# A change to a kernel

A Trainium2 kernel in raw Bass. Each change is traced through the code before it is run; then its result is given, and at the end why.

## The inputs

The reference program's inputs, by name, type and shape:

~~~text
L0_attn_inputs: float32 [2, 2048, 1024]
L0_attn_conv_w: float32 [3, 1024, 768]
L0_attn_conv_b: float32 [768]
L0_attn_wq: float32 [256, 16, 64]
L0_attn_bq: float32 [16, 64]
L0_attn_wk: float32 [256, 16, 64]
L0_attn_bk: float32 [16, 64]
L0_attn_wv: float32 [256, 16, 64]
L0_attn_bv: float32 [16, 64]
L0_attn_wo: float32 [16, 64, 256]
L0_attn_bo: float32 [256]
L0_attn_proj_w: float32 [256, 1024]
L0_attn_proj_b: float32 [1024]
L0_ffn_W_base: float32 [1024, 1024]
L0_ffn_b_base: float32 [1024]
L0_ffn_W_gate: float32 [8, 1024]
L0_ffn_W_thr: float32 [1, 1024]
L0_ffn_b_thr: float32 [1]
L0_ffn_A: float32 [8, 16, 1024]
L0_ffn_B: float32 [8, 1024, 16]
~~~

## The kernel

This version passes the check below. Parts that the changes do not touch are left out, as marked.

~~~python
from contextlib import ExitStack
import numpy as np
import concourse.bass as bass
from concourse import mybir
F32 = mybir.dt.float32
F32R = mybir.dt.float32r
ALU = mybir.AluOpType
ACT = mybir.ActivationFunctionType
AX_X = mybir.AxisListType.X
P = 128
BATCH, SEQ, DM = 2, 2048, 1024
TOK = BATCH * SEQ
TAPS = 3
WB = 256
HEADS, DH = 16, 64
HE = HEADS * DH
EXPERTS, RANK = 8, 16
ER = EXPERTS * RANK
ST = 512
NST = TOK // ST
ST_SEQ = SEQ // ST
BLK = ST // P
NBLK = TOK // P
CC = DM // P
CF = 3 * WB // P
KC = WB // P
HP = HEADS // 2
WIN = ST + TAPS - 1
XS = 4
WCOLS = DM + ER + EXPERTS + 2
GATE0 = DM + ER
BANKS = ((0, 512), (512, 896), (896, WCOLS))
SWEEPS = 2
UNITS = SWEEPS * NST
SF = CF // SWEEPS
# ... lines 36 to 42 left out
MAX_THRESHOLD, SCALING = 1.0 / 8.0, 2.0
HI, LO = 0, 1
PASSES = ((HI, HI), (HI, LO), (LO, HI))
class AttentionStart:
    V, Q, K = (4, 6), (0, 2), (2, 4)
    WV, WQ, WK, WO = range(4)
    NW = KC * HE
    def __init__(self, ctx, nc):
        def sb(name, shape, dt):
            return ctx.enter_context(nc.sbuf_tensor(name, shape, dt))
        def sem(name):
            return ctx.enter_context(nc.semaphore(name))
        NW, TILE = self.NW, CF * ST
        self.arena = sb("weights", [P, ARENA], F32R)
        self.stage = sb("weight_stage", [P, NW], F32)
        self.craw = sb("conv_tile", [P, CF, ST], F32)
        self.mask = sb("causal_mask", [P, P], F32)
        self.ident = sb("identity", [P, P], F32)
        self.bq, self.bk = sb("q_bias", [P, HP], F32), sb("k_bias", [P, HP], F32)
        self.bv, self.bo = sb("v_bias_rows", [P, HE], F32), sb("o_bias", [P, KC], F32)
        self.start = [2 * NW * n for n in range(3)] + [6 * NW + 2 * TILE]
        self.w = [self.arena[:, a:a + 2 * NW].rearrange("p (i n) -> p i n", i=2) for a in self.start]
        self.cs = self.arena[:, 6 * NW:6 * NW + 2 * TILE].rearrange("p (i f n) -> p i f n", i=2, f=CF)
        self.bias_loaded = sem("attn_bias_loaded")
        self.stage_loaded = sem("weight_stage_loaded")
        self.wq_loaded = sem("wq_loaded")
        self.w_hi, self.w_lo = sem("attn_w_hi"), sem("attn_w_lo")
        self.zeroed, self.masks = sem("attn_zeroed"), sem("attn_masks")
        self.c_loaded = sem("conv_tile_loaded")
        self.c_hi, self.c_lo = sem("conv_tile_hi"), sem("conv_tile_lo")
        self.conv_stored = sem("conv_stored")
def conv_phase(nc, xT, conv_w, conv_b, convT, attn, attn_w, q_bias, k_bias, v_bias, o_bias):
    COLS = SF * P
    PAIRS = ST // 2
    LAST_UNIT = UNITS - 1
    with ExitStack() as ctx:
        def sb(name, shape, dt):
            return ctx.enter_context(nc.sbuf_tensor(name, shape, dt))
        def sem(name):
            return ctx.enter_context(nc.semaphore(name))
        w = attn.arena[:].rearrange("p (c i k n) -> p c i k n", c=CC, i=2, k=PROD)
        wraw = sb("conv_w_raw", [P, 2, TAPS, COLS], F32)
        wq_raw = wraw[:].rearrange("p i k n -> p (i k n)")[:, 0:attn.NW]
# ... lines 86 to 88 left out
        xraw = sb("x_raw", [P, XS, 2, PAIRS + 1], F32)
        xmix = sb("x_mixed", [P, 2, PROD, PAIRS], F32)
        xs = sb("x_split", [P, XS, 2, PROD, PAIRS], F32R)
        mid = sb("conv_mid", [P, SF, 2, PAIRS], F32)
        midmix = sb("conv_mid_mixed", [P, SF, 2, PAIRS], F32)
        out = sb("conv_out", [P, SF, ST], F32)
        bias = sb("conv_bias", [P, CF], F32)
        acc = [[ctx.enter_context(nc.psum_tensor(f"conv_acc{f}{i}", [P, 2, PAIRS], F32)) for i in range(2)]
               for f in range(SF)]
        bias_loaded = sem("conv_bias_loaded")
        w_loaded = [sem(f"conv_w_loaded{i}") for i in range(2)]
        w_half, w_sum, w_mix = sem("conv_w_halved"), sem("conv_w_summed"), sem("conv_w_mixed")
        w_hi, w_lo = sem("conv_w_hi"), sem("conv_w_lo")
        x_loaded = [sem(f"x_loaded{i}") for i in range(XS)]
# ... lines 103 to 107 left out
        stored = attn.conv_stored
# ... lines 109 to 120 left out
        block = ctx.enter_context(nc.Block())
        @block.sync
        def _(sp):
            def unit(t, sweep, u):
                for c in range(CC):
                    if c >= XS or not (isinstance(u, int) and u == 0):
                        sp.wait_ge(x_mix, CC * u + c - XS + 1)
                    sp.dma_start(xraw[:, c % XS, :, :], xT[t, c]).then_inc(x_loaded[c % XS], 16)
                    if sweep is not None:
                        n = CC * sweep + c
                        if n >= 2:
                            sp.wait_ge(w_lo, 2 * (n - 1))
                        sp.dma_start(wraw[:, n % 2, :, :], conv_w[sweep, c]).then_inc(w_loaded[n % 2], 16)
                    if c == CC - 1 and not (isinstance(u, int) and u == 0):
                        store(u - 1)
            def store(u):
                sp.wait_ge(out_ready, SF * u + SF)
                sp.dma_start(convT[u], out[:]).then_inc(stored, 16)
            sp.dma_start(bias[:], conv_b).then_inc(bias_loaded, 16)
            for sweep in range(SWEEPS):
                unit(0, sweep, NST * sweep)
                with sp.Fori(1, NST - 1) as t:
                    unit(t, None, NST * sweep + t)
                if sweep == SWEEPS - 1:
                    sp.dma_start(attn.stage[:], attn_w[attn.WV]).then_inc(attn.stage_loaded, 16)
                    sp.wait_ge(w_lo, 2 * SWEEPS * CC)
                    sp.dma_start(wq_raw, attn_w[attn.WQ]).then_inc(attn.wq_loaded, 16)
                    sp.wait_ge(stored, 16 * (NST + 1))
                    for i in range(SWEEPS):
                        sp.dma_start(attn.craw[:, i * SF:(i + 1) * SF, :], convT[i * NST]).then_inc(attn.c_loaded, 16)
                    for b, src in ((attn.bq, q_bias), (attn.bk, k_bias), (attn.bv, v_bias.partition_broadcast(P)),
                                   (attn.bo, o_bias)):
                        sp.dma_start(b[:], src).then_inc(attn.bias_loaded, 16)
                unit(NST - 1, None, NST * sweep + NST - 1)
            for n, before in ((attn.WK, attn.WV), (attn.WO, attn.WK)):
                sp.wait_ge(attn.w_lo, before + 1)
                sp.dma_start(attn.stage[:], attn_w[n]).then_inc(attn.stage_loaded, 16)
            store(LAST_UNIT)
        @block.gpsimd
        def _(pool):
            nc.gpsimd.memset(attn.mask[:], 0.0).then_inc(attn.zeroed, 1)
            nc.gpsimd.memset(attn.ident[:], 0.0).then_inc(attn.zeroed, 1)
            for n in range(SWEEPS * CC):
                pool.wait_ge(w_half, n + 1)
                nc.gpsimd.tensor_tensor(wsum[:], whalf[:, 0, :], whalf[:, 2, :], ALU.add).then_inc(w_sum, 1)
                pool.wait_ge(w_sum, n + 1)
                if n > 0:
                    pool.wait_ge(w_lo, 2 * n)
                nc.gpsimd.tensor_tensor(wmix[:, 0, :], wsum[:], whalf[:, 1, :], ALU.add).then_inc(w_mix, 1)
                nc.gpsimd.tensor_tensor(wmix[:, 1, :], wsum[:], whalf[:, 1, :], ALU.subtract).then_inc(w_mix, 1)
            pool.wait_ge(attn.zeroed, 2)
            nc.gpsimd.affine_select(out=attn.mask[:], in_=attn.mask[:], compare_op=ALU.is_ge, fill=MASKED, base=0,
                                    pattern=[[-1, P]], channel_multiplier=1).then_inc(attn.masks, 1)
            nc.gpsimd.affine_select(out=attn.ident[:], in_=attn.ident[:], compare_op=ALU.not_equal, fill=1.0, base=0,
                                    pattern=[[-1, P]], channel_multiplier=1).then_inc(attn.masks, 1)
# ... lines 176 to 303 left out
        def _(pe):
            def unit(u, sweep):
                for c in range(CC):
                    if sweep is not None:
                        pe.wait_ge(w_lo, 2 * (CC * sweep + c + 1))
                    pe.wait_ge(x_lo, CC * u + c + 1)
                    for f in range(SF):
                        if c == 0 and not (isinstance(u, int) and u == 0):
                            pe.wait_ge(out_ready, SF * (u - 1) + f + 1)
                        for k in range(PROD):
                            for i, (a, b) in enumerate(PASSES):
                                last = nc.tensor.matmul(acc[f][k // 2][:, k % 2, :], w[:, c, a, k, f * P:(f + 1) * P],
                                                        xs[:, c % XS, b, k, :],
                                                        start=(c == 0 and k % 2 == 0 and i == 0),
                                                        stop=(c == CC - 1 and k % 2 == 1 and i == 2),
                                                        skip_group_check=True)
                        if c == CC - 1:
                            last.then_inc(acc_done, 1)
                    if c < CC - 1:
                        last.then_inc(x_used, 1)
            for sweep in range(SWEEPS):
# ... lines 325 to 331 stand in the diff
            return ctx.enter_context(nc.sbuf_tensor(name, shape, dt))
        def psum(name):
            return ctx.enter_context(nc.psum_tensor(name, [P, ST], F32))
        def sem(name):
            return ctx.enter_context(nc.semaphore(name))
        w, cs, craw = attn.w, attn.cs, attn.craw
        mask, ident = attn.mask, attn.ident
        bq, bk, bv, bo = attn.bq, attn.bk, attn.bv, attn.bo
# ... lines 340 to 347 stand in the diff
        inv = sb("prob_inv_sum", [P, 2, 2 * BLK], F32)
        oT = sb("heads_out", [P, 2, 2, ST], F32R)
        probsT = sb("probs_T", [P, 2, ST], F32)
        y = sb("attn_out", [P, KC, ST], F32)
        ps_qt, ps_kt = psum("ps_q_and_probsT0"), psum("ps_k_and_probsT1")
        ps_s = [psum("ps_scores0"), psum("ps_scores1")]
        ps_o, ps_v = psum("ps_heads_out"), psum("ps_v")
        ps_y = [psum("ps_out0"), psum("ps_out1")]
        def wqkv(n, part, kc, cols):
            return w[n][:, part, :].rearrange("p (k n) -> p k n", k=KC)[:, kc, cols]
        def wo(part, s, cols):
            return w[attn.WO][:, part, :].rearrange("p (k n) -> p k n", k=HP)[:, s, cols]
        w_hi, w_lo = attn.w_hi, attn.w_lo
        c_loaded, c_hi, c_lo = attn.c_loaded, attn.c_hi, attn.c_lo
        v_done, v_ready = sem("v_done"), sem("v_ready")
        qk_done, q_ready, k_ready = sem("qk_done"), sem("q_ready"), sem("k_ready")
        s_done = sem("scores_done")
        scores_seen = sem("scores_seen")
        masked = sem("scores_masked")
        ntop_ready = sem("neg_max_ready")
# ... lines 368 to 374 stand in the diff
        def pair(t, s):
            return HP * t + s
        def exists(t, s):
            return not isinstance(t, int) or 0 <= pair(t, s) < PAIRS
        def tiles(eng, tile):
            tile(0)
# ... lines 381 to 386 stand in the diff
        def _(sp):
            def load_conv(t):
                sp.wait_ge(c_lo, 3 * t)
                for sweep in range(2):
                    part = slice(sweep * CF // 2, (sweep + 1) * CF // 2)
                    sp.dma_start(craw[:, part, :], convT[t + sweep * NST]).then_inc(c_loaded, 16)
            def store(t):
                sp.wait_ge(y_ready, KC * t + KC)
                sp.dma_start(yT[t], y[:]).then_inc(stored, 16)
            sp.wait_ge(attn.conv_stored, 16 * UNITS)
            load_conv(1)
# ... lines 398 to 406 stand in the diff
                for a, b in parts:
                    nc.scalar.activation(cs[:, HI, a:b, :], craw[:, a:b, :], ACT.Copy).then_inc(c_hi, 1)
            def q_out(g, s):
                act.wait_ge(qk_done, 2 * g + 1)
                nc.scalar.activation(qT[:, s % 2, :], ps_qt[:], ACT.Identity, bias=bq[:, s:s + 1]).then_inc(q_ready, 1)
            def exp(g, s):
# ... lines 413 to 419 stand in the diff
            def probsT_out(g):
                act.wait_ge(t_done, 2 * g + 1)
                nc.scalar.activation(probsT[:, 0, :], ps_qt[:], ACT.Copy).then_inc(t0_ready, 1)
            def heads_out(g, s):
                act.wait_ge(o_done, g + 1)
                nc.scalar.activation(oT[:, s % 2, HI, :], ps_o[:], ACT.Copy).then_inc(o_hi, 1)
            def out(t, first):
                if not first:
                    act.wait_ge(stored, 16 * t)
# ... lines 429 to 440 stand in the diff
                        act.wait_ge(qk_done, 2 * pair(t, HP))
                        split([Q, K])
                    if exists(t, s + 1):
                        exp(pair(t, s + 1), s + 1)
# ... lines 445 to 452 stand in the diff
            act.wait_ge(attn.stage_loaded, 48)
            nc.scalar.activation(w[attn.WO][:, HI, :], attn.stage[:], ACT.Copy).then_inc(w_hi, 1)
# ... lines 455 to 460 stand in the diff
            def split(t, parts):
                for n, (a, b) in parts:
                    dve.wait_ge(c_hi, 3 * t + n + 1)
                    nc.vector.tensor_tensor(cs[:, LO, a:b, :], craw[:, a:b, :], cs[:, HI, a:b, :].bitcast(F32),
                                            ALU.subtract).then_inc(c_lo, 1)
            def v_out(n, b, cols):
                dve.wait_ge(v_done, n + 1)
                nc.vector.tensor_tensor(v[:, b, cols], ps_v[:], bv[:, cols], ALU.add).then_inc(v_ready, 1)
            def k_out(g, s):
                dve.wait_ge(qk_done, 2 * g + 2)
                nc.vector.tensor_scalar(kT[:, s % 2, :], ps_kt[:], bk[:, s:s + 1], None, ALU.add).then_inc(k_ready, 1)
            def mask_max(g, s):
                for j in range(2):
                    dve.wait_ge(s_done, 2 * g + j + 1)
                    dve.sem_inc(scores_seen, 1)
                    heads = slice(j * BLK, (j + 1) * BLK)
# ... lines 477 to 483 stand in the diff
                    nc.vector.tensor_scalar(ntop[:, s % 2, heads], top[:, s % 2, heads], -SCORE_SCALE, None,
                                            ALU.mult).then_inc(ntop_ready, 1)
            def normalize(g, s):
# ... lines 487 to 489 left out
                nc.vector.tensor_tensor(probs[:, s % 2, :, :], probs[:, s % 2, :, :],
                                        inv[:, s % 2, :].unsqueeze(2).broadcast_to([P, 2 * BLK, P]),
                                        ALU.mult).then_inc(normed, 1)
            def probsT_out(g):
                dve.wait_ge(t_done, 2 * g + 2)
                nc.vector.tensor_copy(probsT[:, 1, :], ps_kt[:]).then_inc(t1_ready, 1)
            def heads_out(g, s):
# ... lines 497 to 502 stand in the diff
                    if s == V_SPLIT and exists(t, HP):
                        split(t + 1, [(0, V)])
                    if exists(t, s + 2):
                        k_out(pair(t, s + 2), (s + 2) % HP)
                    if s == QK_SPLIT and exists(t, HP):
                        split(t + 1, [(1, Q), (2, K)])
                    if exists(t, s + 1):
                        mask_max(pair(t, s + 1), s + 1)
                    probsT_out(pair(t, s))
                    if s < BLK or exists(t, HP):
# ... lines 513 to 518 stand in the diff
            v_out(1, 1, slice(0, ST))
            k_out(1, 1)
            dve.wait_ge(attn.masks, 2)
            mask_max(0, 0)
            for b in range(2, BLK):
                v_out(b, b, slice(0, ST))
            dve.wait_ge(w_hi, attn.WO + 1)
            nc.vector.tensor_tensor(w[attn.WO][:, LO, :], attn.stage[:], w[attn.WO][:, HI, :].bitcast(F32),
# ... lines 527 to 532 stand in the diff
                if not (isinstance(n, int) and n == 0):
                    pe.wait_ge(v_ready, n)
                i = 0
                for kc in range(KC):
                    for a, c in PASSES:
                        last = nc.tensor.matmul(ps_v[:], cs[:, a, V[0] + kc, b * P:(b + 1) * P], wqkv(attn.WV, c, kc, cols),
                                                start=(i == 0), stop=(i == 5))
                        i += 1
                last.then_inc(v_done, 1)
            def project_qk(g, s, copied=None, count=0):
                for n, (weight, part, out) in enumerate(((attn.WQ, Q, ps_qt), (attn.WK, K, ps_kt))):
# ... lines 544 to 546 left out
                    for kc in range(KC):
                        for a, c in PASSES:
                            last = nc.tensor.matmul(out[:], wqkv(weight, a, kc, slice(s * P, (s + 1) * P)),
# ... lines 550 to 552 left out
            def make_scores(g, s, first):
# ... lines 554 to 557 left out
                for j in range(2):
                    rows = slice(j * DH, (j + 1) * DH)
                    for b in range(BLK):
                        cols = slice(b * P, (b + 1) * P)
                        last = nc.tensor.matmul(ps_s[j][:, cols], qT[rows, s % 2, cols], kT[rows, s % 2, cols],
# ... lines 563 to 585 left out
            def add_out(t, g, s, first):
# ... lines 587 to 589 left out
                for m in range(KC):
                    for i, (a, c) in enumerate(PASSES):
                        last = nc.tensor.matmul(ps_y[m][:], wo(a, s, slice(m * P, (m + 1) * P)), oT[:, s % 2, c, :],
# ... lines 593 to 618 left out
            pe.wait_ge(w_lo, attn.WK + 1)
            pe.wait_ge(c_lo, 3)
            project_v(0, 0, slice(0, ST))
            project_qk(0, 0)
            project_v(1, 1, slice(0, ST))
            project_qk(1, 1, (q_ready, k_ready), 1)
            make_scores(0, 0, True)
            for b in range(2, BLK):
                project_v(b, b, slice(0, ST))
            pe.wait_ge(attn.masks, 2)
            tiles(pe, tile)
# ... lines 630 to 636 stand in the diff
        def psum(name):
# ... lines 638 to 653 stand in the diff
        res = sb("residual_sum", [P, 2, DM], F32)
        ot = sb("out_tile", [P, 2, DM], F32)
# ... lines 656 to 667 left out
        hw = sb("h_weighted", [P, ER], F32)
        hT = sb("h_weighted_T", [P, 2, P], F32R)
# ... lines 670 to 683 stand in the diff
        var_ready = [sem(f"ln{k + 1}_var_ready") for k in range(2)]
        rstd_ready = [sem(f"ln{k + 1}_rstd_ready") for k in range(2)]
# ... lines 686 to 694 left out
        out_ready = sem("out_ready")
# ... lines 696 to 705 stand in the diff
            with eng.Fori(1, NBLK // 2 - 2) as m:
# ... lines 707 to 710 left out
        def last(n, d):
# ... lines 712 to 742 stand in the diff
                sp.wait_ge(stored[par], 16 * (NBLK // 2))
        @block.gpsimd
        def _(pool):
            def add_proj_b(i, par):
                pool.wait_ge(x_loaded[par], 8 * (i - par) + 16)
                nc.gpsimd.tensor_tensor(xt[:, par, :], xt[:, par, :], pb[:], ALU.add).then_inc(xb_ready, 1)
            def add_base_b(i, par, reuse):
# ... lines 750 to 752 left out
                nc.gpsimd.tensor_tensor(x1b[:, par, :], x1[:, par, :], bb[:], ALU.add).then_inc(x1b_ready, 1)
# ... lines 754 to 759 left out
            def window(i, par, n):
                if not last(n, 1):
                    inverse_root(i + 1, 0)
                if not last(n, 2):
                    add_proj_b(i + 2, par)
                if n != 0:
                    inverse_root(i - 1, 1)
                if not last(n, 1):
# ... lines 768 to 770 left out
            nc.gpsimd.memset(eps[:], EPS).then_inc(id_zeroed, 1)
# ... lines 772 to 790 stand in the diff
                nc.scalar.activation(ge[:], hg[:, ER:ER + EXPERTS], ACT.Exp, bias=ngm[:, 0:1],
                                     accum_out=den[:, 0:1]).then_inc(ge_ready, 1)
                nc.scalar.activation(den[:, 1:2], hg[:, ER + EXPERTS:ER + EXPERTS + 1], ACT.Exp, scale=-1.0,
                                     bias=bt[:, 1:2]).then_inc(ge_ready, 1)
            def split_hT(i, par):
                act.wait_ge(hT_done, i + 1)
                nc.scalar.activation(hT[:, HI, :], ps_f[par][2][:, HT0:HT0 + P], ACT.Copy).then_inc(hT_hi, 1)
            def split_xT(i):
                for h in range(2):
                    act.wait_ge(xT_done, 2 * i + h + 1)
# ... lines 801 to 819 stand in the diff
            windows(act, window)
        @block.vector
        def _(dve):
            def layernorm(i, k, src, dst, step, ready):
                base = LN_STEPS * i
                for h in range(2):
                    nc.vector.bn_stats(stats[:, k, h, :], src[:, h * ST:(h + 1) * ST]).then_inc(step, 1)
# ... lines 827 to 833 left out
            def first_norm(i, par, reuse):
                dve.wait_ge(xb_ready, i + 1)
                for h in range(2):
                    dve.wait_ge(proj_done, 2 * i + h + 1)
                    cols = slice(h * ST, (h + 1) * ST)
# ... lines 839 to 844 left out
            def second_norm(i, par, reuse):
                dve.wait_ge(x1b_ready, i + 1)
                dve.wait_ge(base_done, i + 1)
                for n, (a, b) in enumerate(BANKS):
                    b = min(b, DM)
                    nc.vector.tensor_tensor(res[:, 1, a:b], ps_f[par][n][:, 0:b - a], x1b[:, par, a:b],
                                            ALU.add).then_inc(res2_ready, 1)
                dve.wait_ge(res2_ready, 3 * i + 3)
# ... lines 853 to 859 stand in the diff
            def gate(i, par):
                base = GATE_STEPS * i
                dve.wait_ge(gate_done, i + 1)
                nc.vector.tensor_copy(hg[:], ps_f[par][2][:, P:LAST]).then_inc(hg_ready, 1)
# ... lines 864 to 866 left out
                nc.vector.tensor_scalar(den[:, 1:2], den[:, 1:2], 1.0, 1.0 / MAX_THRESHOLD, ALU.add,
                                        ALU.mult).then_inc(gate_step, 1)
# ... lines 869 to 883 left out
                nc.vector.scalar_tensor_tensor(
# ... lines 885 to 887 left out
                    op0=ALU.mult, op1=ALU.mult).then_inc(hw_ready, 1)
            def split_hT(i, par):
                dve.wait_ge(hT_hi, i + 1)
                nc.vector.tensor_tensor(hT[:, LO, :], ps_f[par][2][:, HT0:HT0 + P], hT[:, HI, :].bitcast(F32),
                                        ALU.subtract).then_inc(hT_lo, 1)
            def split_xT(i):
                for h in range(2):
                    dve.wait_ge(xT_hi, 2 * i + h + 1)
                    part = slice(4 * h, 4 * h + 4)
                    nc.vector.tensor_tensor(x1T[:, LO, part, :], ps_a[h][:].rearrange("p (c n) -> p c n", c=4),
                                            x1T[:, HI, part, :].bitcast(F32), ALU.subtract).then_inc(xT_lo, 1)
            def window(i, par, n):
# ... lines 900 to 923 stand in the diff
            second_norm(NBLK - 1, 1, True)
        @block.tensor
        def _(pe):
            def project(i, par, first):
                pe.wait_ge(y_lo, i + 1)
                if not first:
                    pe.wait_ge(xT_lo, 2 * i)
                for h in range(2):
# ... lines 932 to 938 stand in the diff
            def transpose_x1(i, par):
                pe.wait_ge(x1_ready, i + 1)
                for h in range(2):
                    for c in range(4):
                        mm = nc.tensor.transpose(ps_a[h][:, c * P:(c + 1) * P],
                                                 x1[:, par, (4 * h + c) * P:(4 * h + c + 1) * P], ident[:])
                    mm.then_inc(xT_done, 1)
            def base(i, par, reuse):
                pe.wait_ge(xT_lo, 2 * i + 2)
                if reuse:
                    pe.wait_ge(res2_ready, 3 * (i - 1))
                for n in (2, 0, 1):
# ... lines 951 to 957 stand in the diff
                        mm.then_inc(gate_done, 1)
            def transpose_h(i, par):
                pe.wait_ge(hw_ready, i + 1)
                nc.tensor.matmul(ps_f[par][2][:, HT0:HT0 + P], hw[:], ident[:], is_transpose=True, start=False,
                                 stop=True, skip_group_check=True).then_inc(hT_done, 1)
            def experts(i, par):
                pe.wait_ge(hT_lo, i + 1)
                for n, (a0, b0) in enumerate(BANKS):
                    b0 = min(b0, DM)
                    for k, (a, b) in enumerate(PASSES):
                        mm = nc.tensor.matmul(ps_f[par][n][:, 0:b0 - a0], hT[:, a, :], wb[:, b, a0:b0],
                                              start=False, stop=(k == 2), skip_group_check=True)
                mm.then_inc(base_done, 1)
            def window(i, par, n):
                base(i, par, n is None or n >= 2)
                transpose_h(i, par)
                if not last(n, 1):
                    transpose_x1(i + 1, 1 - par)
# ... lines 976 to 987 stand in the diff
    yT = nc.dram_tensor("yT_scratch", [P, KC, TOK], F32).ap()
    with ExitStack() as ctx:
# ... lines 990 to 998 stand in the diff
    def __getitem__(self, t):
        return self.ap[:, :, bass.ds(t * self.width, self.width)]
def kernel(**inputs):
# ... lines 1002 to 1005 left out
    padded = np.zeros((BATCH, DM, SEQ + TAPS - 1), x.dtype)
# ... lines 1007 to 1014 left out
    ffn_w = np.concatenate([a["L0_ffn_W_base"], a["L0_ffn_A"].reshape(ER, DM), a["L0_ffn_W_gate"],
# ... lines 1016 to 1035 left out
    ins = {k: nc.dram_tensor(f"in_{k}", v.shape, mybir.dt.from_np(v.dtype), kind="ExternalInput").ap() for k, v in arrays.items()}
# ... lines 1037 to 1040 left out
~~~

## The check

Each version is built for the chip and then run in the instruction-level simulator with its race detector on. The run must end, and the outputs must be finite and agree with the reference within bounds. A version can fail by a data race, a semaphore race, a deadlock, NaN or inf, wrong values, a read of memory that it has not written, or a refusal by the build. The simulator fills memory that was never written with NaN and refuses most reads of bytes that still belong to an earlier tile.

## Change 1, to the kernel above

~~~diff
--- before.py
+++ after.py
@@ -325,7 +325,41 @@
                 unit(NST * sweep, sweep)
                 with pe.Fori(NST * sweep + 1, NST * (sweep + 1)) as u:
                     unit(u, None)
-def attention_phase(nc, convT, attn, yT):
+class FfnStart:
+    EARLY = 2
+    def __init__(self, ctx, nc, attn, proj_w, ffn_w, lora_b):
+        def sb(name, shape, dt):
+            return ctx.enter_context(nc.sbuf_tensor(name, shape, dt))
+        def sem(name):
+            return ctx.enter_context(nc.semaphore(name))
+        def parts(a, n):
+            return attn.arena[:, a:a + 2 * n].rearrange("p (i n) -> p i n", i=2)
+        early = sb("ffn_weights", [P, self.EARLY, 2, WCOLS], F32R)
+        wq = attn.start[attn.WQ]
+        self.wp = [parts(attn.start[attn.WV] + 2 * DM * k, DM) for k in range(KC)]
+        self.wf = [early[:, k, :, :] for k in range(self.EARLY)]
+        self.wf += [parts(wq + 2 * WCOLS * k, WCOLS) for k in range(CC - self.EARLY)]
+        self.wb = parts(attn.start[attn.WO] + 2 * attn.NW, DM)
+        self.stage = [attn.stage, sb("weight_stage1", [P, WCOLS], F32)]
+        f = [(ffn_w[k], self.wf[k], WCOLS) for k in range(CC)]
+        p = [(proj_w[k], self.wp[k], DM) for k in range(KC)]
+        self.B_NUMBER = self.EARLY
+        self.weights = f[:self.EARLY] + [(lora_b, self.wb, DM)] + p + f[self.EARLY:]
+        self.AFTER_V, self.AFTER_QK = self.EARLY + 1, self.EARLY + 1 + KC
+        raw = attn.craw[:].rearrange("p f n -> p (f n)")
+        self.xt = raw[:, 0:2 * DM].rearrange("p (i n) -> p i n", i=2)
+        self.yr = raw[:, 2 * DM:2 * DM + 2 * KC * P].rearrange("p (i k n) -> p i k n", i=2, k=KC)
+        self.ys = sb("y_split", [P, 2, 2, KC, P], F32R)
+        self.pb = sb("proj_b_rows", [P, DM], F32)
+        self.w_loaded = [sem(f"ffn_w_loaded{i}") for i in range(2)]
+        self.w_hi, self.w_lo = sem("ffn_w_hi"), sem("ffn_w_lo")
+        self.pb_loaded = sem("proj_b_loaded")
+        self.x_loaded = [sem(f"x_tile_loaded{i}") for i in range(2)]
+        self.y_loaded = [sem(f"y_loaded{i}") for i in range(2)]
+        self.xb_ready = sem("x_plus_bias_ready")
+        self.y_hi, self.y_lo = sem("y_hi"), sem("y_lo")
+        self.attn_stored = sem("attn_out_stored")
+def attention_phase(nc, convT, attn, yT, ffn, x, y_blocks, proj_b):
     PAIRS = NST * HP
     with ExitStack() as ctx:
         def sb(name, shape, dt):
@@ -340,8 +374,7 @@
         v = sb("v_heads", [P, BLK, HE], F32)
         qT = sb("q_pair", [P, 2, ST], F32)
         kT = sb("k_pair", [P, 2, ST], F32)
-        scores = sb("scores", [P, 2, 2 * BLK, P], F32)
-        probs = sb("probs", [P, 2, 2 * BLK, P], F32)
+        probs = sb("scores_and_probs", [P, 2, 2 * BLK, P], F32)
         top = sb("score_max", [P, 2, 2 * BLK], F32)
         ntop = sb("score_neg_max", [P, 2, 2 * BLK], F32)
         total = sb("prob_sum", [P, 2, 2 * BLK], F32)
@@ -368,7 +401,7 @@
         exps, inv_ready, normed = sem("exps"), sem("inv_sum_ready"), sem("probs_normed")
         t_done, t0_ready, t1_ready = sem("probsT_done"), sem("probsT0_ready"), sem("probsT1_ready")
         o_done, o_hi, o_lo = sem("heads_out_done"), sem("heads_out_hi"), sem("heads_out_lo")
-        y_done, y_ready, stored = sem("attn_out_done"), sem("attn_out_ready"), sem("attn_out_stored")
+        y_done, y_ready, stored = sem("attn_out_done"), sem("attn_out_ready"), ffn.attn_stored
         block = ctx.enter_context(nc.Block())
         V, Q, K = attn.V, attn.Q, attn.K
         V_SPLIT, QK_SPLIT = 4, 5
@@ -381,6 +414,10 @@
             with eng.Fori(1, NST - 1) as t:
                 tile(t)
             tile(NST - 1)
+        def is_last(t):
+            return isinstance(t, int) and t == NST - 1
+        FFN_STEPS = ((0,), (1,), (2,), (), (3,), (4, 5), (6, 7), (8, 9))
+        Y_STEP = 3
         def v_group(t, s):
             return pair(t, s) + BLK, s % BLK, slice(ST, 2 * ST) if s < BLK else slice(0, ST)
         @block.sync
@@ -398,9 +435,25 @@
             with sp.Fori(1, NST - 1) as t:
                 store(t - 1)
                 load_conv(t + 1)
-            store(NST - 2)
+            sp.wait_ge(c_lo, 3 * NST)
+            sp.wait_ge(stored, 16)
+            for i in range(2):
+                sp.dma_start(ffn.yr[:, i, :, :], y_blocks[i]).then_inc(ffn.y_loaded[i], 16)
+                sp.dma_start(ffn.xt[:, i, :], x[i]).then_inc(ffn.x_loaded[i], 16)
+            sp.dma_start(ffn.pb[:], proj_b.partition_broadcast(P)).then_inc(ffn.pb_loaded, 16)
+            for n, (src, _, cols) in enumerate(ffn.weights):
+                if n == ffn.AFTER_V:
+                    store(NST - 2)
+                if n >= 2:
+                    sp.wait_ge(ffn.w_lo, n - 1)
+                sp.dma_start(ffn.stage[n % 2][:, 0:cols], src).then_inc(ffn.w_loaded[n % 2], 16)
             store(NST - 1)
-            sp.wait_ge(stored, 16 * NST)
+        @block.gpsimd
+        def _(pool):
+            pool.wait_ge(ffn.pb_loaded, 16)
+            for i in range(2):
+                pool.wait_ge(ffn.x_loaded[i], 16)
+                nc.gpsimd.tensor_tensor(ffn.xt[:, i, :], ffn.xt[:, i, :], ffn.pb[:], ALU.add).then_inc(ffn.xb_ready, 1)
         @block.scalar
         def _(act):
             def split(parts):
@@ -413,7 +466,7 @@
                 for j in range(2):
                     act.wait_ge(ntop_ready, 2 * g + j + 1)
                     for i in range(j * BLK, (j + 1) * BLK):
-                        last = nc.scalar.activation(probs[:, s % 2, i, :], scores[:, s % 2, i, :], ACT.Exp,
+                        last = nc.scalar.activation(probs[:, s % 2, i, :], probs[:, s % 2, i, :], ACT.Exp,
                                                     bias=ntop[:, s % 2, i:i + 1], scale=SCORE_SCALE,
                                                     accum_out=total[:, s % 2, i:i + 1])
                 last.then_inc(exps, 1)
@@ -429,12 +482,27 @@
                 for m in range(KC):
                     act.wait_ge(y_done, KC * t + m + 1)
                     nc.scalar.activation(y[:, m, :], ps_y[m][:], ACT.Identity, bias=bo[:, m:m + 1]).then_inc(y_ready, 1)
+            def split_ffn(n):
+                _, dst, cols = ffn.weights[n]
+                act.wait_ge(ffn.w_loaded[n % 2], 16 * (n // 2 + 1))
+                if n >= ffn.AFTER_V:
+                    act.wait_ge(v_done, PAIRS)
+                if n >= ffn.AFTER_QK:
+                    act.wait_ge(qk_done, 2 * PAIRS)
+                nc.scalar.activation(dst[:, HI, :], ffn.stage[n % 2][:, 0:cols], ACT.Copy,
+                                     scale=SCALING if n == ffn.B_NUMBER else 1.0).then_inc(ffn.w_hi, 1)
+            def split_y():
+                for i in range(2):
+                    act.wait_ge(ffn.y_loaded[i], 16)
+                    nc.scalar.activation(ffn.ys[:, i, HI, :, :], ffn.yr[:, i, :, :], ACT.Copy).then_inc(ffn.y_hi, 1)
             def tile(t):
                 for s in range(HP):
                     if s == V_SPLIT and exists(t, HP):
                         act.wait_ge(c_loaded, 32 * (t + 2))
                         act.wait_ge(v_done, pair(t, s) + BLK)
                         split([V])
+                    if s == 2 and exists(t, -1):
+                        out(t - 1, isinstance(t, int) and t == 1)
                     if exists(t, s + 2):
                         q_out(pair(t, s + 2), (s + 2) % HP)
                     if s == QK_SPLIT and exists(t, HP):
@@ -445,8 +513,11 @@
                     probsT_out(pair(t, s))
                     if exists(t, s - 1):
                         heads_out(pair(t, s - 1), s - 1)
-                    if s == 2 and exists(t, -1):
-                        out(t - 1, isinstance(t, int) and t == 1)
+                    if is_last(t):
+                        for n in FFN_STEPS[s]:
+                            split_ffn(n)
+                        if s == Y_STEP:
+                            split_y()
             act.wait_ge(attn.bias_loaded, 64)
             q_out(0, 0)
             q_out(1, 1)
@@ -455,6 +526,7 @@
             exp(0, 0)
             tiles(act, tile)
             heads_out(PAIRS - 1, HP - 1)
+            split_ffn(len(ffn.weights) - 1)
             out(NST - 1, False)
         @block.vector
         def _(dve):
@@ -477,7 +549,7 @@
                     for b in range(BLK):
                         i = j * BLK + b
                         last = nc.vector.tensor_tensor_reduce(
-                            out=scores[:, s % 2, i, :], in0=ps_s[j][:, b * P:(b + 1) * P], in1=mask[:], scale=1.0,
+                            out=probs[:, s % 2, i, :], in0=ps_s[j][:, b * P:(b + 1) * P], in1=mask[:], scale=1.0,
                             scalar=LOWEST, op0=ALU.add, op1=ALU.max, accum_out=top[:, s % 2, i:i + 1])
                     last.then_inc(masked, 1)
                     dve.wait_ge(masked, 2 * g + j + 1)
@@ -497,6 +569,20 @@
                 dve.wait_ge(o_hi, g + 1)
                 nc.vector.tensor_tensor(oT[:, s % 2, LO, :], ps_o[:], oT[:, s % 2, HI, :].bitcast(F32),
                                         ALU.subtract).then_inc(o_lo, 1)
+            def split_ffn(n):
+                _, dst, cols = ffn.weights[n]
+                raw, hi, lo = ffn.stage[n % 2][:, 0:cols], dst[:, HI, :].bitcast(F32), dst[:, LO, :]
+                dve.wait_ge(ffn.w_hi, n + 1)
+                if n == ffn.B_NUMBER:
+                    nc.vector.scalar_tensor_tensor(out=lo, in0=raw, scalar=SCALING, in1=hi, op0=ALU.mult,
+                                                   op1=ALU.subtract).then_inc(ffn.w_lo, 1)
+                else:
+                    nc.vector.tensor_tensor(lo, raw, hi, ALU.subtract).then_inc(ffn.w_lo, 1)
+            def split_y():
+                for i in range(2):
+                    dve.wait_ge(ffn.y_hi, i + 1)
+                    nc.vector.tensor_tensor(ffn.ys[:, i, LO, :, :], ffn.yr[:, i, :, :],
+                                            ffn.ys[:, i, HI, :, :].bitcast(F32), ALU.subtract).then_inc(ffn.y_lo, 1)
             def tile(t):
                 for s in range(HP):
                     normalize(pair(t, s), s)
@@ -513,6 +599,11 @@
                         v_out(*v_group(t, s))
                     if exists(t, s - 1):
                         heads_out(pair(t, s - 1), s - 1)
+                    if is_last(t):
+                        for n in FFN_STEPS[s]:
+                            split_ffn(n)
+                        if s == Y_STEP:
+                            split_y()
             dve.wait_ge(attn.bias_loaded, 64)
             v_out(0, 0, slice(0, ST))
             k_out(0, 0)
@@ -527,6 +618,7 @@
                                     ALU.subtract).then_inc(w_lo, 1)
             tiles(dve, tile)
             heads_out(PAIRS - 1, HP - 1)
+            split_ffn(len(ffn.weights) - 1)
         @block.tensor
         def _(pe):
             def project_v(n, b, cols):
@@ -630,7 +722,7 @@
             weigh_v(PAIRS - 1, HP - 1, pair(NST, 0), False)
             for g in (PAIRS - 2, PAIRS - 1):
                 add_out(NST - 1, g, g % HP, False)
-def ffn_phase(nc, x, yT, proj_w, proj_b, ffn_w, lora_b, b_base, b_thr, out):
+def ffn_phase(nc, x, yT, ffn, b_base, b_thr, out):
     with ExitStack() as ctx:
         def sb(name, shape, dt):
             return ctx.enter_context(nc.sbuf_tensor(name, shape, dt))
@@ -638,16 +730,11 @@
             return ctx.enter_context(nc.psum_tensor(name, [P, ST], F32))
         def sem(name):
             return ctx.enter_context(nc.semaphore(name))
-        wp = sb("proj_weights", [P, KC, 2, DM], F32R)
-        wf = sb("ffn_weights", [P, CC, 2, WCOLS], F32R)
-        wb = sb("lora_b_weights", [P, 2, DM], F32R)
-        wraw = sb("ffn_w_raw", [P, 2, WCOLS], F32)
-        pb, bb = sb("proj_b_rows", [P, DM], F32), sb("base_b_rows", [P, DM], F32)
+        wp, wf, wb = ffn.wp, ffn.wf, ffn.wb
+        pb, bb = ffn.pb, sb("base_b_rows", [P, DM], F32)
         bt = sb("thr_b", [P, 2], F32)
         ident = sb("identity2", [P, P], F32)
-        xt = sb("x_tile", [P, 2, DM], F32)
-        yr = sb("y_raw", [P, 2, KC, P], F32)
-        ys = sb("y_split", [P, 2, 2, KC, P], F32R)
+        xt, yr, ys = ffn.xt, ffn.yr, ffn.ys
         x1 = sb("x1", [P, 2, DM], F32)
         x1b = sb("x1_plus_bias", [P, 2, DM], F32)
         x1T = sb("x1_T", [P, 2, CC, P], F32R)
@@ -670,14 +757,10 @@
         ps_a = [psum("ps_a0"), psum("ps_a1")]
         ps_f = [[psum(f"ps_f{i}{n}") for n in range(3)] for i in range(2)]
         HT0 = LAST
-        w_loaded = [sem(f"ffn_w_loaded{i}") for i in range(2)]
-        w_hi, w_lo = sem("ffn_w_hi"), sem("ffn_w_lo")
         bias_loaded, bt_ready = sem("ffn_bias_loaded"), sem("thr_b_negated")
         id_zeroed, id_ready = sem("identity_zeroed"), sem("identity_ready")
-        x_loaded = [sem(f"x_tile_loaded{i}") for i in range(2)]
-        y_loaded = [sem(f"y_loaded{i}") for i in range(2)]
-        xb_ready = sem("x_plus_bias_ready")
-        y_hi, y_lo = sem("y_hi"), sem("y_lo")
+        x_loaded, y_loaded = ffn.x_loaded, ffn.y_loaded
+        xb_ready, y_hi, y_lo = ffn.xb_ready, ffn.y_hi, ffn.y_lo
         proj_done = sem("proj_done")
         res1_ready, res2_ready = sem("res1_ready"), sem("res2_ready")
         ln1_step, ln2_step = sem("ln1_step"), sem("ln2_step")
@@ -696,10 +779,6 @@
         stored = [sem(f"out_stored{i}") for i in range(2)]
         block = ctx.enter_context(nc.Block())
         LN_STEPS, GATE_STEPS = 3, 7
-        weights = [(proj_w[k], wp[:, k, :, :], DM) for k in range(KC)]
-        weights += [(ffn_w[k], wf[:, k, :, :], WCOLS) for k in range(CC)]
-        weights += [(lora_b, wb[:], DM)]
-        NWT = len(weights)
         def windows(eng, window):
             for i in range(2):
                 window(i, i, i)
@@ -712,31 +791,23 @@
             return n is not None and n + d >= NBLK
         @block.sync
         def _(sp):
-            def load(i, par, reuse):
-                if reuse:
-                    sp.wait_ge(res1_ready, 2 * i - 2)
+            def load(i, par):
+                sp.wait_ge(res1_ready, 2 * i - 2)
                 sp.dma_start(xt[:, par, :], x[i]).then_inc(x_loaded[par], 16)
-                if reuse:
-                    sp.wait_ge(y_lo, i - 1)
+                sp.wait_ge(y_lo, i - 1)
                 sp.dma_start(yr[:, par, :, :], yT[i]).then_inc(y_loaded[par], 16)
             def store(i, par):
                 sp.wait_ge(out_ready, i + 1)
                 sp.dma_start(out[i], ot[:, par, :]).then_inc(stored[par], 16)
             def window(i, par, n):
                 if not last(n, 3):
-                    load(i + 3, 1 - par, True)
+                    load(i + 3, 1 - par)
                 if n != 0:
                     store(i - 1, 1 - par)
-            for n, (src, _, cols) in enumerate(weights):
-                if n >= 2:
-                    sp.wait_ge(w_lo, n - 1)
-                sp.dma_start(wraw[:, n % 2, 0:cols], src).then_inc(w_loaded[n % 2], 16)
-                if n < 2:
-                    load(n, n, False)
-                if n == 1:
-                    for b, src in ((pb[:], proj_b), (bb[:], b_base), (bt[:, 0:1], b_thr)):
-                        sp.dma_start(b, src.partition_broadcast(P)).then_inc(bias_loaded, 16)
-            load(2, 0, True)
+            for b, src in ((bb[:], b_base), (bt[:, 0:1], b_thr)):
+                sp.dma_start(b, src.partition_broadcast(P)).then_inc(bias_loaded, 16)
+            sp.wait_ge(ffn.attn_stored, 16 * NST)
+            load(2, 0)
             windows(sp, window)
             store(NBLK - 1, 1)
             for par in range(2):
@@ -772,19 +843,16 @@
             pool.wait_ge(id_zeroed, 3)
             nc.gpsimd.affine_select(out=ident[:], in_=ident[:], compare_op=ALU.not_equal, fill=1.0, base=0,
                                     pattern=[[-1, P]], channel_multiplier=1).then_inc(id_ready, 1)
-            pool.wait_ge(bias_loaded, 48)
-            add_proj_b(0, 0)
-            add_proj_b(1, 1)
             inverse_root(0, 0)
+            pool.wait_ge(bias_loaded, 32)
             add_base_b(0, 0, False)
             windows(pool, window)
             inverse_root(NBLK - 1, 1)
         @block.scalar
         def _(act):
-            def split_y(i, par, reuse):
+            def split_y(i, par):
                 act.wait_ge(y_loaded[par], 8 * (i - par) + 16)
-                if reuse:
-                    act.wait_ge(proj_done, 2 * (i - 1))
+                act.wait_ge(proj_done, 2 * (i - 1))
                 nc.scalar.activation(ys[:, par, HI, :, :], yr[:, par, :, :], ACT.Copy).then_inc(y_hi, 1)
             def gate_exps(i):
                 act.wait_ge(ngm_ready, i + 1)
@@ -801,19 +869,12 @@
                     nc.scalar.activation(x1T[:, HI, 4 * h:4 * h + 4, :], ps_a[h][:], ACT.Copy).then_inc(xT_hi, 1)
             def window(i, par, n):
                 if not last(n, 2):
-                    split_y(i + 2, par, True)
+                    split_y(i + 2, par)
                 gate_exps(i)
                 split_hT(i, par)
                 if not last(n, 1):
                     split_xT(i + 1)
-            for n, (_, w, cols) in enumerate(weights):
-                act.wait_ge(w_loaded[n % 2], 16 * (n // 2 + 1))
-                nc.scalar.activation(w[:, HI, :], wraw[:, n % 2, 0:cols], ACT.Copy,
-                                     scale=SCALING if n == NWT - 1 else 1.0).then_inc(w_hi, 1)
-                if n == 1:
-                    split_y(0, 0, False)
-                    split_y(1, 1, False)
-            act.wait_ge(bias_loaded, 48)
+            act.wait_ge(bias_loaded, 32)
             nc.scalar.mul(bt[:, 1:2], bt[:, 0:1], -1.0).then_inc(bt_ready, 1)
             act.wait_ge(bt_ready, 1)
             split_xT(0)
@@ -853,7 +914,7 @@
                 if reuse:
                     dve.wait_ge(stored[par], 8 * (i - par))
                 layernorm(i, 1, res[:, 1, :], ot[:, par, :], ln2_step, out_ready)
-            def split_y(i, par, reuse):
+            def split_y(i, par):
                 dve.wait_ge(y_hi, i + 1)
                 nc.vector.tensor_tensor(ys[:, par, LO, :, :], yr[:, par, :, :], ys[:, par, HI, :, :].bitcast(F32),
                                         ALU.subtract).then_inc(y_lo, 1)
@@ -900,24 +961,13 @@
                 if not last(n, 1):
                     first_norm(i + 1, 1 - par, n != 0)
                 if not last(n, 2):
-                    split_y(i + 2, par, True)
+                    split_y(i + 2, par)
                 gate(i, par)
                 if n != 0:
                     second_norm(i - 1, 1 - par, n is None or n >= 3)
                 split_hT(i, par)
                 if not last(n, 1):
                     split_xT(i + 1)
-            for n, (_, w, cols) in enumerate(weights):
-                dve.wait_ge(w_hi, n + 1)
-                raw, hi, lo = wraw[:, n % 2, 0:cols], w[:, HI, :].bitcast(F32), w[:, LO, :]
-                if n < NWT - 1:
-                    nc.vector.tensor_tensor(lo, raw, hi, ALU.subtract).then_inc(w_lo, 1)
-                else:
-                    nc.vector.scalar_tensor_tensor(out=lo, in0=raw, scalar=SCALING, in1=hi, op0=ALU.mult,
-                                                   op1=ALU.subtract).then_inc(w_lo, 1)
-                if n == 1:
-                    split_y(0, 0, False)
-                    split_y(1, 1, False)
             first_norm(0, 0, False)
             split_xT(0)
             windows(dve, window)
@@ -932,7 +982,7 @@
                     n = 0
                     for kc in range(KC):
                         for a, b in PASSES:
-                            mm = nc.tensor.matmul(ps_a[h][:], ys[:, par, a, kc, :], wp[:, kc, b, h * ST:(h + 1) * ST],
+                            mm = nc.tensor.matmul(ps_a[h][:], ys[:, par, a, kc, :], wp[kc][:, b, h * ST:(h + 1) * ST],
                                                   start=(n == 0), stop=(n == 5))
                             n += 1
                     mm.then_inc(proj_done, 1)
@@ -951,7 +1001,7 @@
                     a0, b0 = BANKS[n]
                     for kc in range(CC):
                         for k, (a, b) in enumerate(PASSES):
-                            mm = nc.tensor.matmul(ps_f[par][n][:, 0:b0 - a0], x1T[:, a, kc, :], wf[:, kc, b, a0:b0],
+                            mm = nc.tensor.matmul(ps_f[par][n][:, 0:b0 - a0], x1T[:, a, kc, :], wf[kc][:, b, a0:b0],
                                                   start=(kc == 0 and k == 0), stop=(n == 2 and kc == CC - 1 and k == 2),
                                                   skip_group_check=True)
                     if n == 2:
@@ -976,12 +1026,11 @@
                 experts(i, par)
                 if not last(n, 2):
                     project(i + 2, par, False)
-            pe.wait_ge(w_lo, KC)
+            pe.wait_ge(ffn.w_lo, len(ffn.weights))
             project(0, 0, True)
             pe.wait_ge(id_ready, 1)
             transpose_x1(0, 0)
             project(1, 1, False)
-            pe.wait_ge(w_lo, NWT)
             windows(pe, window)
 def build(nc, ins, out):
     convT = nc.dram_tensor("convT_scratch", [2 * NST, P, CF // 2, ST], F32).ap()
@@ -990,9 +1039,9 @@
         attn = AttentionStart(ctx, nc)
         conv_phase(nc, ins["xT"], ins["conv_w"], ins["conv_b"], convT, attn, ins["attn_w"], ins["q_bias"],
                    ins["k_bias"], ins["v_bias"], ins["o_bias"])
-        attention_phase(nc, convT, attn, TileColumns(yT, ST))
-    ffn_phase(nc, ins["x"], TileColumns(yT, P), ins["proj_w"], ins["proj_b"], ins["ffn_w"], ins["lora_b"],
-              ins["b_base"], ins["b_thr"], out)
+        ffn = FfnStart(ctx, nc, attn, ins["proj_w"], ins["ffn_w"], ins["lora_b"])
+        attention_phase(nc, convT, attn, TileColumns(yT, ST), ffn, ins["x"], TileColumns(yT, P), ins["proj_b"])
+        ffn_phase(nc, ins["x"], TileColumns(yT, P), ffn, ins["b_base"], ins["b_thr"], out)
 class TileColumns:
     def __init__(self, ap, width):
         self.ap, self.width = ap, width
~~~

### Trace

1. Hunks in order.
- `FfnStart` is new: views into `attn.arena` and `craw`, new `ffn_weights`, `weight_stage1`, `y_split` and `proj_b_rows`, and semaphores that outlive attention.
- `scores` is merged into `probs`.
- `stored` becomes `ffn.attn_stored`.
- SP drops its closing wait in attention and gains y, x, bias and weight loads around `store(NST - 2)`.
- A gpsimd block adds proj bias to x tiles 0 and 1.
- ACT and DVE gain `split_ffn` and `split_y`. ACT `out` moves earlier in step 2.
- `ffn_phase` loses its weight loads and first splits. Its bias count becomes 32 and its PE waits merge. `wp[kc]` and `wf[kc]` are now lists.

2. Arena indices. NW=2*1024=2048 and TILE=6*512=3072. The starts are WV 0, WQ 4096, WK 8192, `cs` 12288..18432 and WO 18432..22528. The `wp` parts take 0..4096. WCOLS=1024+128+8+2=1162, so the six late `wf` parts take 4096..18040, which stays below WO. `wb` takes 22528..24576. The ARENA line is left out; the conv view needs 8*2*PROD*384, which is 24576 if PROD is 4 (also unseen). The end then matches exactly.

3. Are those regions free when overwritten? There are 11 weights, with AFTER_V=3 and AFTER_QK=5. V groups number 0..3 in the prologue and `pair+4` later. The last is t=7, s=3, number 63, so `v_done` ends at 64=PAIRS. Weights 3 and 4 wait on that before writing WV. Weights 5..10 wait on `qk_done` 128, after which WQ, WK and `cs` have no reader. `act.wait_ge(qk_done, 2 * PAIRS)` closes the arena question.

4. Stage slots. Weight n goes to slot n%2, and SP waits `w_lo >= n-1`, meaning weight n-2 is split. n=2 waits for 1, n=5 for 4 and n=10 for 9. The loads reach 16*(n//2+1): n=0 gives 16, n=5 gives 48, n=10 gives 96. Each parity has one load outstanding. `attn.stage` last held WO. DVE splits that before its tile loop, and SP waits for `c_lo` 24, which comes after it on DVE's FIFO queue.

5. Can SP stall everyone? `c_lo` 24 comes from tile 6's splits. SP loads 0..2, with n=2 needing the split of weight 0 in step 0 of tile 7. Before n=3 it runs `store(6)`, needing `y_ready` 14, which ACT produces in step 2. Weight 3 is used in step 4, so it can arrive. In step 5 ACT takes 4 and 5; the load of 5 needs `w_lo` 4, from DVE's step 4. Steps 6 and 7 take 6..9 and the tail takes 10. No cycle appears.

6. Does moving `out(t-1)` ahead of `q_out` deadlock ACT? The PE tile body is left out. Its printed tail leaves add_out for 62 and 63, which implies step g handles g-2. Tile t-1's last addition then falls in step 1, whose inputs come from earlier ACT steps. No printed line contradicts that.

7. Merged `probs`. In step g, `mask_max` for g+1 writes the slot of g-1. Readers of g-1 are exp, normalize and the PE transposes. DVE's `probsT_out(g-1)` in the prior step waited for `t_done` 2(g-1)+2, so these have finished. Exp in place reads and writes the same elements after `ntop_ready`. The merge is ordered.

8. `craw` reuse. `xt` and `yr` use 2048+512=2560 of 3072 floats. SP waits for all 24 `c_lo` first, and DVE had waited for ACT's `c_hi`. `y_blocks[0]` and `[1]` are columns 0..255, inside y tile 0. ACT's `act.wait_ge(stored, 16 * t)` paces the stores, so by then store 0 is complete and the 16 is not made of mixed partial increments.

9. FFN counts. `x_loaded` and `y_loaded` stand at 16; tile 2 brings 32, matching 8*(2-0)+16. `xb_ready`, `y_hi` and `y_lo` start at 2, as the later i+1 waits expect. Two bias DMAs give 32. PE waits for `w_lo` 11. `load(2, 0)` waits for `res1_ready` 2 and `y_lo` 1, and follows the `attn_stored` 128 wait, so DRAM `yT` is ordered.

10. Who orders the last store's read of SBUF `y`? Formerly attention ended with `sp.wait_ge(stored, 16 * NST)`. Now it ends on `store(NST - 1)`, a DMA reading `y[:]`, and the context frees `y`. The 128 wait sits only on SP in FFN, after two bias DMAs. ACT, DVE, PE and Pool do not wait on it.

11. Do FFN buffers lie on `y`? Both phases now allocate above the same outer tensors. With in-order stack placement, attention holds v 16384, qT and kT 8192, probs 8192, four small ones 256, oT 8192 and probsT 4096. So `y` is at about 45312..49408. FFN holds bb 4096, bt 8, ident 512, then x1, x1b, x1T, res and ot at 8192 each, ending near 45576. The tail of `ot`, and after it the small buffers of the left-out lines, `hw` and `hT`, fall on `y`. The small ones probably include `eps` and `stats`.

12. First trips there: Pool does `nc.gpsimd.memset(eps[:], EPS)` with no wait, and DVE writes stats in `first_norm(0, 0, False)`, whose chain is y_lo, w_lo, proj_done and xb_ready. None of these includes store 7. A block end can line up engines, but the Trainium skill's page on DMA says DMA engines finish independently of the issuing sequencer, with about 2 us fixed cost, and only the full completion count shows that a DMA is done. Whether the builder's block end also waits for DMAs is not printed.

13. Is the conv phase alike? It too leaves `store(LAST_UNIT)` open, but its `out` lies beyond xs and mid, near 80 KB, while attention ends near 49 KB. There the open read is not overwritten, so it does not close step 12.

14. Space. Outer 123976 plus FfnStart 18592+4648+4096+4096=31432 gives 155408. With attention's 49408 it is 204816, against about 212,800. FFN is similar. The new operands are legal: Pool touches SBUF only, and the scalar_tensor_tensor form is moved unchanged.

15. Weighing: counts, arena reuse and slots hold. The one opening is the unwaited final read of `y` against early FFN writes in the same bytes. It depends on stack placement and on the block end not waiting for DMAs. The forecast is a data race between the last attention store and an FFN write.

Verdict before the run: it fails with a data race (chance of passing: 36 in 100).

### Result

The version read memory that it had not written, or went out of bounds.

~~~text
RuntimeError: Attempt to read data for sbuf tensor attn_out (id: 40) accessed memory that's potentially conflicting with
  - minus_half (line 728, 
~~~

## Trying a fix

Steps 10 to 12 found this: `attn_out` (id 40) is `y`, read by the last store; `minus_half` (line 728, after which the message is cut) is likely a left-out small FFN buffer on it. SP must again await all 128 before attention's block ends, covering every engine.

~~~diff
--- before.py
+++ after.py
@@ -449,4 +449,5 @@
                 sp.dma_start(ffn.stage[n % 2][:, 0:cols], src).then_inc(ffn.w_loaded[n % 2], 16)
             store(NST - 1)
+            sp.wait_ge(stored, 16 * NST)
         @block.gpsimd
         def _(pool):
~~~

Eight stores of 16 make 128, so the wait can be met, and `y` is read before FFN buffers take its bytes. Nothing is allocated. Step 13 omitted the 31432 bytes of `FfnStart`: attention now ends near 80840, so `y` may touch conv `out` near 79904. Its first write follows tile 0's `c_loaded` 64, whose loads follow the `conv_stored` wait, so that looks ordered. A later FFN fault could still have been hidden. Chance of passing: 88 in 100.

The patched version passed the check.

The pass confirms that holding attention open until all eight stores finish removes the refusal. It does not show how the block end aligns the engines; the patched version was not run on a chip. The patch cures the fault and gives up the last store's overlap with the FFN's start. "SP must again await all 128" is too strong: keeping `y` in the outer context, with its 4096 bytes counted, is another place to mend. The try's "likely" is too weak. The hunk headers place line 728 in `sb` of `ffn_phase`, so `minus_half` is an FFN buffer, and the message says that it conflicts with `y`. Its shape and its first write are in left-out lines.

## Why change 1 failed

The deciding rule is in the message: a DMA's read of an SBUF tensor may not touch bytes that now belong to another tensor. The stated check words this only for an earlier tile's bytes, while here the other tensor is the later one. Before the change, attention's closing wait on SP kept attention's block from ending until the last read of `y` had ended.

On a chip the hazard is real: the Trainium skill's DMA page makes the full semaphore count the only proof that a transfer is done. Actual corruption was not run.

The trace in hindsight. Steps 10 to 12 hold and decide the case. Step 15 went wrong in the kind of failure, "a data race between the last attention store and an FFN write": the run was refused over who owns the bytes. Step 11 had already shown them changing owner under a pending read, and the two classes were never weighed.

Step 13 is also false: "its `out` lies beyond xs and mid, near 80 KB, while attention ends near 49 KB" mixes bases. `FfnStart` is built after `conv_phase` and adds 31432, so by the printed shapes attention ends at 80840 and `y` spans 76744 to 80840 above the conv base. Conv `out` starts at about 79904, if the left-out weight buffers have the shapes their uses suggest, so they likely overlap. What orders that is `sp.wait_ge(attn.conv_stored, 16 * UNITS)` before `load_conv(1)`, whose data tile 0's splits await before `out(0)` writes `y`. The patched version keeps that overlap and that order.

To carry over. When a change removes a phase's closing wait on a store, check whether the next phase allocates over the store's source, measuring both phases' offsets from one common base. If it does, look for a wait that orders the first write there after the store, as `conv_stored` does for conv `out`. Where there is none, expect this simulator to be able to refuse the pending read by ownership.
